# A change to a kernel

A Trainium2 kernel in Tile for eight cores. Each change is traced through the code before it is run; then its result is given, and at the end why.

## The reference

~~~python
import numpy as np
import jax
import jax.numpy as jnp
def _softmax(x, axis=-1):
    return jax.nn.softmax(x, axis=axis)
def _gelu(x):
    return jax.nn.gelu(x, approximate=True)
def _silu(x):
    return jax.nn.silu(x)
def _sigmoid(x):
    return jax.nn.sigmoid(x)
def _layernorm(x, axis=-1, eps=1e-05):
    m = jnp.mean(x, axis=axis, keepdims=True)
    v = jnp.var(x, axis=axis, keepdims=True)
    return (x - m) / jnp.sqrt(v + eps)
def _scatter_add(tgt, idx, src, axis=0):
    return tgt.at[idx].add(src)
def _segment_sum(src, seg, n):
    return jax.ops.segment_sum(src, seg, n)
kernel_name = 'mk_rec_standalone_d1_rec_r8_a2f685'
def setup_float32(seed: int=0):
    np.random.seed(seed)
    _w = jnp.asarray
    def _rec_inputs():
        import jax
        import jax.numpy as jnp
        _rk = jax.random.key(0)
        r_entity_idxs = jax.random.bernoulli(jax.random.fold_in(_rk, 1), 0.5, (1024, 12500)).astype(jnp.float32)
        return r_entity_idxs
    r_entity_idxs = _rec_inputs()
    def _L0_rec_setup():
        import jax, jax.numpy as jnp
        import numpy as np
        BATCH = 256
        N_ENTITIES = 12500
        LATENT = 128
        key = jax.random.key(0)
        k1, k2 = jax.random.split(key)
        entity_idxs = jax.random.randint(k1, (BATCH, N_ENTITIES), 0, 2).astype(jnp.float32)
        W = jax.random.normal(k2, (LATENT, N_ENTITIES), dtype=jnp.float32) * (1.0 / np.sqrt(N_ENTITIES))
        return {'entity_idxs': entity_idxs, 'W': W}
    _L0_rec_all = _L0_rec_setup()
    _L0_rec_in = {k: v for k, v in _L0_rec_all.items() if k in ('W',)}
    del _L0_rec_all
    return {'r_entity_idxs': r_entity_idxs, 'L0_rec_W': _L0_rec_in['W']}
def reference_float32(r_entity_idxs, L0_rec_W):
    import jax
    import jax.numpy as jnp
    def _L0_rec_ref(entity_idxs, W):
        import jax, jax.numpy as jnp
        import numpy as np
        BATCH = 256
        N_ENTITIES = 12500
        LATENT = 128
        entities = jnp.einsum('be,le->bl', entity_idxs, W)
        s = jnp.sum(entity_idxs, axis=1)
        s_safe = jnp.where(s != 0, s, 1.0)
        scale = jnp.where(s != 0, 1.0 / s_safe, 1.0)
        return entities * scale[:, None]
    y = _L0_rec_ref(r_entity_idxs, L0_rec_W)
    return y
_drawn_inputs = setup_float32
def setup_float32(seed=0):
    import zlib
    import numpy as np
    out = dict(_drawn_inputs(seed))
    spreads = {}
    factors = {}
    for name, (base, spread) in spreads.items():
        noise = np.random.default_rng([zlib.crc32(name.encode()), seed]).standard_normal(out[name].shape)
        drawn = base * np.exp(spread * noise) if base else spread * noise
        out[name] = jnp.asarray(drawn.astype(out[name].dtype))
    for name, factor in factors.items():
        out[name] = (out[name] * factor).astype(out[name].dtype)
    return out
def setup_inputs():
    return {k: jnp.asarray(v).astype(jnp.bfloat16) for k, v in setup_float32(0).items()}
def reference(**inputs):
    out = reference_float32(**{k: v.astype(jnp.float32) for k, v in inputs.items()})
    return jax.tree.map(lambda v: v.astype(jnp.bfloat16), out)
~~~

## The kernel

This version passes the check below.

~~~python
import concourse.bass as bass
from concourse import mybir
from concourse.libnrt import ArmIdentity
from concourse.masks import make_identity
from concourse.replica_groups import get_dma_mask_from_physical
BF = mybir.dt.bfloat16
F32 = mybir.dt.float32
U32 = mybir.dt.uint32
ALU = mybir.AluOpType
P = 128
E = 12500
CE = 1536
G = CE // 4
NB = 8
CB = G // 64
REM0 = 8 * CE
REM = E - REM0
LOADS = [(0, 4), (4, 8), (12, 4), (16, 4), (20, 4), (24, 4), (28, 4)]
NA = 3
R1 = 2 * NA
R2 = NB - R1
LEFT = {0: (6, 7), 1: (0, 3), 2: (1, 4), 3: (2, 5)}
GROUPS = [list(range(8))]
PE_, ACT_, POOL_, SP_, DVE_ = (
    mybir.EngineType.PE,
    mybir.EngineType.Activation,
    mybir.EngineType.Pool,
    mybir.EngineType.SP,
    mybir.EngineType.DVE,
)
def input_shard_spec():
    return {}
def kernel(tc, ins, outs):
    nc = tc.nc
    x, w, out = ins["r_entity_idxs"], ins["L0_rec_W"], outs[0]
    phys_of = {a.logical: a.pa for a in (ArmIdentity(k, n=128) for k in range(128))}
    def mask(src, dst):
        return get_dma_mask_from_physical(phys_of[src].phys, phys_of[dst].phys)
    def units(dst, ranks):
        return sum(mask(dst - dst % 8 + q, dst).bit_count() for q in ranks)
    with (
        tc.tile_pool(name="sb", bufs=1) as sb,
        tc.tile_pool(name="ps", bufs=1, space=bass.MemoryType.PSUM) as ps,
        tc.manual_schedule(engines={PE_, ACT_, DVE_, POOL_, SP_}),
    ):
        ident = sb.tile([P, P], BF, name="ident")
        wst = sb.tile([P, 4, G], BF, name="wst")
        wtr = sb.tile([P, CB, P], U32, name="wtr")
        wt1 = sb.tile([P, CB, 2, 129], BF, name="wt1")
        xst = [sb.tile([P, n, G], BF, name=f"xst{h0}") for h0, n in LOADS]
        def pieces(k):
            for t, (h0, n) in zip(xst, LOADS):
                a, b = max(h0, 4 * k), min(h0 + n, 4 * k + 4)
                if a < b:
                    yield t, a - h0, a - 4 * k, b - a
        xtr = [sb.tile([P, CB, P], U32, name=f"xtr{k}") for k in range(NB)]
        xl = sb.tile([P, 2, 256], BF, name="xl")
        wl = sb.tile([P, 256], BF, name="wl")
        xlt = sb.tile([P, 2, 2, P], BF, name="xlt")
        wlt = sb.tile([P, 2, 129], BF, name="wlt")
        part = [sb.tile([P, 130], BF, name=f"part{k}") for k in range(R1)]
        recv1 = sb.tile([P, 2, 9, 130], BF, name="recv1")
        recv2 = sb.tile([P, R2, 9, 130], BF, name="recv2")
        ygat = sb.tile([P, R1, P], BF, name="ygat")
        y1 = sb.tile([P, 2, P], BF, name="y1")
        y2 = sb.tile([P, R2, P], BF, name="y2")
        small = sb.tile([P, R2 + 2, 4], F32, name="small")
        part += [recv2[:, k, 7, :] for k in range(R2)]
        nc.vector.memset(wt1[:, :, :, 128:129], 1.0)
        nc.vector.memset(wlt[:, :, 128:129], 1.0)
        nc.vector.memset(recv1[:].bitcast(F32), 0.0)
        def rows(k, cols):
            if k < NA:
                return x[k * P : (k + 1) * P, cols]
            first, t = (NA, R1 - NA) if k < R1 else (R1, R2)
            return x[first * P : (first + t) * P, cols].rearrange("(p t) e -> t p e", t=t)[k - first]
        def load_piece(eng, r, k, j, h):
            eng.dma_start(
                out=xst[j][:, 4 * k + h - LOADS[j][0], :],
                in_=rows(k, slice(r * CE, (r + 1) * CE))[32 * h : 32 * (h + 1)].rearrange(
                    "i (g e) -> g i e", g=4
                ),
            )
        for arm in tc.SwitchCoreId([SP_, POOL_], n=128):
            r = arm.logical % 8
            c0 = r * CE
            def load(dst, src):
                for g in range(4):
                    nc.sync.dma_start(
                        out=dst[32 * g : 32 * g + 32, :, :],
                        in_=src(slice(c0 + g * G, c0 + (g + 1) * G)).rearrange(
                            "(h i) e -> i h e", i=32
                        ),
                    )
            for h in range(LOADS[0][1]):
                load_piece(nc.gpsimd, r, 0, 0, h)
            if r in LEFT:
                for j, k in enumerate(LEFT[r]):
                    nc.gpsimd.dma_start(out=xl[:, j, :], in_=rows(k, slice(E - 256, E)))
                nc.gpsimd.dma_start(out=wl[:], in_=w[:, E - 256 : E])
            else:
                nc.gpsimd.memset(xl[:].bitcast(F32), 0.0)
                nc.gpsimd.memset(wl[:].bitcast(F32), 0.0)
            load(wst[:], lambda c: w[:, c])
            for j in range(1, len(LOADS) - 1):
                h0, n = LOADS[j]
                if n == 8:
                    load(xst[j][:], lambda c: x[32 * h0 : 32 * (h0 + n), c])
                else:
                    load(xst[j][:], lambda c: rows(h0 // 4, c))
            for h in (1, 3):
                load_piece(nc.sync, r, NB - 1, len(LOADS) - 1, h)
        make_identity(nc, ident[:])
        def turn(dst, src, c0, c1):
            nc.vector.transpose(
                out=dst[:, c0:c1, :].rearrange("p c (h i) -> p h c i", i=32),
                in_=src.bitcast(U32)[:, :, 32 * c0 : 32 * c1],
            )
        for c in range(0, CB, 2):
            turn(wtr[:], wst[:], c, c + 2)
            nc.scalar.copy(
                out=wt1[:, c : c + 2, :, 0:128].rearrange("p c t l -> p c l t"),
                in_=wtr[:, c : c + 2, :].bitcast(BF).rearrange("p c (l t) -> p c l t", t=2),
            )
        def keep_busy(acc, n):
            for _ in range(n):
                nc.tensor.matmul(
                    acc[:],
                    lhsT=wtr[:, CB - 1, 0:64].bitcast(BF),
                    rhs=wtr[:, CB - 2 : CB, :].bitcast(BF).rearrange("p c e -> p (c e)"),
                    start=True,
                    stop=True,
                )
        def evac(dst, acc):
            nc.scalar.copy(out=dst[:, 0:128], in_=acc[:, 0:128])
            nc.scalar.copy(out=dst.bitcast(F32)[:, 64:65], in_=acc[:, 128:129])
        def turns(k, sizes=(4,), cuts=((0, CB),)):
            for t, a, b, m in pieces(k):
                assert m == sum(sizes), (k, m)
                h = 0
                for q, n in enumerate(sizes):
                    for c0, c1 in cuts if q == len(sizes) - 1 else [(0, CB)]:
                        turn(
                            xtr[k][:, :, 32 * h : 32 * (h + n)],
                            t[:, a + h : a + h + n, :],
                            c0,
                            c1,
                        )
                    h += n
        def product(k, acc):
            xb = xtr[k][:].bitcast(BF).rearrange("p c (b t) -> p c t b", t=2)
            for c in range(CB):
                for t in range(2):
                    nc.tensor.matmul(
                        acc[:, 0:129],
                        lhsT=xb[:, c, t, :],
                        rhs=wt1[:, c, t, :],
                        start=(c == 0 and t == 0),
                        stop=(c == CB - 1 and t == 1),
                    )
        sizes = [128, REM - 128]
        def left_turn():
            o = 256 - REM
            tp = ps.tile([P, 2, 3, P], BF, name="tp")
            for q, sz in enumerate(sizes):
                for j, t in enumerate((xl[:, 0, :], xl[:, 1, :], wl[:])):
                    nc.tensor.transpose(
                        tp[0:sz, q, j, :], t[:, o + q * P : o + q * P + sz], ident[:]
                    )
            for q, sz in enumerate(sizes):
                nc.scalar.copy(out=xlt[0:sz, q, :, :], in_=tp[0:sz, q, 0:2, :])
                nc.scalar.copy(out=wlt[0:sz, q, 0:128], in_=tp[0:sz, q, 2, :])
        accr = [ps.tile([P, 512], F32, name=f"accr{j}") for j in range(2)]
        def left():
            for j in range(2):
                for q, sz in enumerate(sizes):
                    nc.tensor.matmul(
                        accr[j][:, 0:129],
                        lhsT=xlt[0:sz, q, j, :],
                        rhs=wlt[0:sz, q, :],
                        start=q == 0,
                        stop=q == 1,
                    )
                evac(recv2[:, j, 8, :], accr[j])
                nc.scalar.copy(
                    out=recv1[:, j, 8, :].bitcast(F32)[:, 64:65], in_=accr[j][:, 128:129]
                )
        def fold(acc, srcs):
            for j, s in enumerate(srcs):
                nc.tensor.matmul(
                    acc[:, 0:128],
                    lhsT=ident[:],
                    rhs=s,
                    start=False,
                    stop=j == len(srcs) - 1,
                    skip_group_check=True,
                )
        def divisor(sm, got):
            nc.vector.reduce_sum(
                out=sm[:, 0:1],
                in_=got.bitcast(F32)[:, :, 64:65].rearrange("p r o -> p (r o)"),
                axis=mybir.AxisListType.X,
            )
            nc.vector.scalar_tensor_tensor(
                out=sm[:, 1:2],
                in0=sm[:, 0:1],
                scalar=0.0,
                in1=sm[:, 0:1],
                op0=ALU.is_equal,
                op1=ALU.add,
            )
            nc.vector.reciprocal(out=sm[:, 3:4], in_=sm[:, 1:2])
        with tc.collective(
            replica_groups=GROUPS, shared_outs=[recv1[:], recv2[:], ygat[:]], sems=8
        ) as cc:
            s1a, s1b, s3a, s3b, own, s26, s2near, s2far = cc.sems
            sent = [0] * 128
            def push(me, to, dst, src, sem):
                pa = phys_of[to]
                m = mask(me, to)
                sent[me] += m.bit_count()
                cc.remote_dma(
                    dst,
                    src,
                    remote_sem=sem,
                    local_sem=own,
                    dma_engine_mask=m,
                    pid=pa.pnc,
                    routing_id=pa.rid,
                )
            acc = [
                ps.tile([P, 512], F32, name=f"acc{k}", tag="acc", bufs=2)
                if k < R1
                else ps.tile([P, 512], F32, name=f"acc{k}")
                for k in range(NB)
            ]
            def row_block(k):
                if k:
                    turns(k)
                else:
                    turns(k, (1, 1, 1, 1), ((0, CB // 2), (CB // 2, CB)))
                product(k, acc[k])
                evac(part[k][:] if k < R1 else part[k], acc[k])
            def to_reducer(me, k):
                j, d = k // NA, k % NA + 1
                if me % 8 == d:
                    nc.gpsimd.tensor_copy(recv1[:, j, d, :], part[k][:])
                else:
                    push(me, me - me % 8 + d, recv1[:, j, me % 8, :], part[k][:], (s1a, s1b)[j])
            def peers(r):
                return [q for q in range(8) if q != r]
            keep_busy(acc[NB - 1], 4)
            row_block(0)
            row_block(1)
            for arm in tc.SwitchCoreId([POOL_], n=128):
                to_reducer(arm.logical, 0)
                to_reducer(arm.logical, 1)
                for h in (0, 2):
                    load_piece(nc.gpsimd, arm.logical % 8, NB - 1, len(LOADS) - 1, h)
            row_block(2)
            left_turn()
            row_block(3)
            left()
            for arm in tc.SwitchCoreId([POOL_], n=128):
                me, r = arm.logical, arm.logical % 8
                to_reducer(me, 2)
                to_reducer(me, 3)
                if 1 <= r <= NA:
                    cc.wait_inc(s1a, units(me, peers(r)), acquire=[recv1[:, 0, 0:8, :]])
            row_block(4)
            turns(5)
            fold(accr[0], [recv1[:, 0, j, 0:128] for j in range(8)])
            divisor(small[:, R2, :], recv1[:, 0])
            product(5, acc[5])
            nc.scalar.mul(y1[:, 0, :], accr[0][:, 0:128], small[:, R2, 3:4])
            evac(part[5][:], acc[5])
            turns(6, (4,), ((0, CB // 2), (CB // 2, CB)))
            product(6, acc[6])
            evac(part[6], acc[6])
            turns(7, (2, 2), ((0, 2), (2, 4), (4, CB)))
            product(7, acc[7])
            nc.scalar.copy(out=part[7][:, 0:128], in_=acc[7][:, 0:128])
            nc.vector.tensor_copy(part[7].bitcast(F32)[:, 64:65], acc[7][:, 128:129])
            def store(b, k0, src, n):
                nc.sync.dma_start(
                    out=out[k0 * P : (k0 + n) * P, :].rearrange(
                        "(p k) l -> p k l" if b else "(k p) l -> p k l", p=P
                    ),
                    in_=src,
                )
            for arm in tc.SwitchCoreId([PE_, ACT_, DVE_, POOL_, SP_], n=128):
                me, r = arm.logical, arm.logical % 8
                base = me - r
                to_reducer(me, 4)
                if 1 <= r <= NA:
                    push(me, base, ygat[:, r - 1, :], y1[:, 0, :], s3a)
                to_reducer(me, 5)
                if r:
                    push(me, base, recv2[:, 0, r - 1, :], part[6], s26)
                    push(me, base, recv2[:, 1, r - 1, :], part[7], s2far if r > 3 else s2near)
                if 1 <= r <= NA:
                    cc.wait_inc(s1b, units(me, peers(r)), acquire=[recv1[:, 1, 0:8, :]])
                    fold(accr[1], [recv1[:, 1, j, 0:128] for j in range(8)])
                    divisor(small[:, R2 + 1, :], recv1[:, 1])
                    nc.vector.tensor_scalar(
                        out=y1[:, 1, :],
                        in0=accr[1][:, 0:128],
                        scalar1=small[:, R2 + 1, 3:4],
                        scalar2=None,
                        op0=ALU.mult,
                    )
                    push(me, base, ygat[:, NA + r - 1, :], y1[:, 1, :], s3b)
                if not r:
                    cc.wait_inc(s3a, units(me, range(1, NA + 1)), acquire=[ygat[:, 0:NA, :]])
                    store(False, 0, ygat[:, 0:NA, :], NA)
                    cc.wait_inc(s26, units(me, peers(0)), acquire=[recv2[:, 0, 0:7, :]])
                    fold(acc[6], [recv2[:, 0, j, 0:128] for j in (8, *range(7))])
                    divisor(small[:, 0, :], recv2[:, 0])
                    nc.scalar.mul(y2[:, 0, :], acc[6][:, 0:128], small[:, 0, 3:4])
                    got, sm = recv2[:, 1], small[:, 1, :]
                    cc.wait_inc(s2near, units(me, [1, 2, 3]), acquire=[recv2[:, 1, 0:3, :]])
                    fold(acc[7], [got[:, j, 0:128] for j in (8, 0, 1, 2)])
                    nc.vector.reduce_sum(
                        out=sm[:, 2:3],
                        in_=got[:, 0:3, :].bitcast(F32)[:, :, 64:65].rearrange("p r o -> p (r o)"),
                        axis=mybir.AxisListType.X,
                    )
                    left_s = got[:, 8, :].bitcast(F32)[:, 64:65]
                    nc.vector.tensor_add(out=left_s, in0=left_s, in1=sm[:, 2:3])
                    cc.wait_inc(s2far, units(me, [4, 5, 6, 7]), acquire=[recv2[:, 1, 3:7, :]])
                    fold(acc[7], [got[:, j, 0:128] for j in range(3, 7)])
                    divisor(sm, recv2[:, 1, 3:9, :])
                    nc.scalar.mul(y2[:, 1, :], acc[7][:, 0:128], sm[:, 3:4])
                    cc.wait_inc(s3b, units(me, range(1, NA + 1)), acquire=[ygat[:, NA:, :]])
                    store(True, NA, ygat[:, NA:, :], NA)
                    store(True, R1, y2[:], R2)
                cc.wait_inc(own, sent[me], block_collective=True)
~~~

## The check

Each version is built for the chip and then run in the instruction-level simulator with its race detector on. The run must end, and the outputs must be finite and agree with the reference within bounds. A version can fail by a data race, a semaphore race, a deadlock, NaN or inf, wrong values, a read of memory that it has not written, or a refusal by the build. The simulator fills memory that was never written with NaN and refuses most reads of bytes that still belong to an earlier tile. Tile gives a tile its slot at its first write; tiles of one tag take their slots in the order in which the code first writes them, while other ready work may be reordered; a deadlock over slots is found when the kernel is built.

## Change 1, to the kernel above

~~~diff
--- before.py
+++ after.py
@@ -19,7 +19,7 @@
 NA = 3
 R1 = 2 * NA
 R2 = NB - R1
-LEFT = {0: (6, 7), 1: (0, 3), 2: (1, 4), 3: (2, 5)}
+LEFT = {0: (6, 7), 1: (0,), 2: (1,), 3: (2,), 4: (3,), 5: (4,), 6: (5,), 7: ()}
 GROUPS = [list(range(8))]
 PE_, ACT_, POOL_, SP_, DVE_ = (
     mybir.EngineType.PE,
@@ -64,11 +64,12 @@
         ygat = sb.tile([P, R1, P], BF, name="ygat")
         y1 = sb.tile([P, 2, P], BF, name="y1")
         y2 = sb.tile([P, R2, P], BF, name="y2")
+        four = sb.tile([P, 4], F32, name="four")
+        one = sb.tile([P, 1], F32, name="one")
         small = sb.tile([P, R2 + 2, 4], F32, name="small")
         part += [recv2[:, k, 7, :] for k in range(R2)]
         nc.vector.memset(wt1[:, :, :, 128:129], 1.0)
         nc.vector.memset(wlt[:, :, 128:129], 1.0)
-        nc.vector.memset(recv1[:].bitcast(F32), 0.0)
         def rows(k, cols):
             if k < NA:
                 return x[k * P : (k + 1) * P, cols]
@@ -94,12 +95,14 @@
                     )
             for h in range(LOADS[0][1]):
                 load_piece(nc.gpsimd, r, 0, 0, h)
-            if r in LEFT:
-                for j, k in enumerate(LEFT[r]):
-                    nc.gpsimd.dma_start(out=xl[:, j, :], in_=rows(k, slice(E - 256, E)))
+            for j in range(2):
+                if j < len(LEFT[r]):
+                    nc.gpsimd.dma_start(out=xl[:, j, :], in_=rows(LEFT[r][j], slice(E - 256, E)))
+                else:
+                    nc.gpsimd.memset(xl[:, j, :].bitcast(F32), 0.0)
+            if LEFT[r]:
                 nc.gpsimd.dma_start(out=wl[:], in_=w[:, E - 256 : E])
             else:
-                nc.gpsimd.memset(xl[:].bitcast(F32), 0.0)
                 nc.gpsimd.memset(wl[:].bitcast(F32), 0.0)
             load(wst[:], lambda c: w[:, c])
             for j in range(1, len(LOADS) - 1):
@@ -159,14 +162,15 @@
                         stop=(c == CB - 1 and t == 1),
                     )
         sizes = [128, REM - 128]
+        tp = ps.tile([P, 2, 3, P], BF, name="tp")
         def left_turn():
             o = 256 - REM
-            tp = ps.tile([P, 2, 3, P], BF, name="tp")
             for q, sz in enumerate(sizes):
                 for j, t in enumerate((xl[:, 0, :], xl[:, 1, :], wl[:])):
                     nc.tensor.transpose(
                         tp[0:sz, q, j, :], t[:, o + q * P : o + q * P + sz], ident[:]
                     )
+        def left_copy():
             for q, sz in enumerate(sizes):
                 nc.scalar.copy(out=xlt[0:sz, q, :, :], in_=tp[0:sz, q, 0:2, :])
                 nc.scalar.copy(out=wlt[0:sz, q, 0:128], in_=tp[0:sz, q, 2, :])
@@ -181,17 +185,18 @@
                         start=q == 0,
                         stop=q == 1,
                     )
+            nc.scalar.copy(
+                out=recv1[:, 0, 8, :].bitcast(F32)[:, 64:65], in_=accr[0][:, 128:129]
+            )
+            for j in range(2):
                 evac(recv2[:, j, 8, :], accr[j])
-                nc.scalar.copy(
-                    out=recv1[:, j, 8, :].bitcast(F32)[:, 64:65], in_=accr[j][:, 128:129]
-                )
-        def fold(acc, srcs):
+        def fold(acc, srcs, start=False):
             for j, s in enumerate(srcs):
                 nc.tensor.matmul(
                     acc[:, 0:128],
                     lhsT=ident[:],
                     rhs=s,
-                    start=False,
+                    start=start and j == 0,
                     stop=j == len(srcs) - 1,
                     skip_group_check=True,
                 )
@@ -260,27 +265,56 @@
             row_block(2)
             left_turn()
             row_block(3)
-            left()
+            left_copy()
             for arm in tc.SwitchCoreId([POOL_], n=128):
                 me, r = arm.logical, arm.logical % 8
                 to_reducer(me, 2)
                 to_reducer(me, 3)
+            row_block(4)
+            left()
+            turns(5)
+            product(5, acc[5])
+            evac(part[5][:], acc[5])
+            for arm in tc.SwitchCoreId([PE_, ACT_, POOL_], n=128):
+                me, r = arm.logical, arm.logical % 8
                 if 1 <= r <= NA:
                     cc.wait_inc(s1a, units(me, peers(r)), acquire=[recv1[:, 0, 0:8, :]])
-            row_block(4)
-            turns(5)
-            fold(accr[0], [recv1[:, 0, j, 0:128] for j in range(8)])
-            divisor(small[:, R2, :], recv1[:, 0])
-            product(5, acc[5])
-            nc.scalar.mul(y1[:, 0, :], accr[0][:, 0:128], small[:, R2, 3:4])
-            evac(part[5][:], acc[5])
+                    fold(accr[0], [recv1[:, 0, j, 0:128] for j in range(8)])
+                    t = small[:, R2, :]
+                    p = recv1[:, 0, :, :].bitcast(F32)[:, :, 64:65].rearrange("p r o -> p (r o)")
+                    nc.gpsimd.tensor_add(out=four[:], in0=p[:, 0:4], in1=p[:, 4:8])
+                    nc.gpsimd.tensor_add(out=four[:, 0:2], in0=four[:, 0:2], in1=four[:, 2:4])
+                    nc.gpsimd.tensor_scalar(
+                        out=t[:, 0:1],
+                        in0=four[:, 0:1],
+                        scalar1=four[:, 1:2],
+                        scalar2=p[:, 8:9],
+                        op0=ALU.add,
+                        op1=ALU.add,
+                    )
+                    nc.gpsimd.tensor_scalar(
+                        out=t[:, 1:2],
+                        in0=t[:, 0:1],
+                        scalar1=0.0,
+                        scalar2=t[:, 0:1],
+                        op0=ALU.is_equal,
+                        op1=ALU.add,
+                    )
+                    nc.gpsimd.tensor_tensor(
+                        out=t[:, 3:4], in0=one[:], in1=t[:, 1:2], op=ALU.divide
+                    )
+                    nc.scalar.mul(y1[:, 0, :], accr[0][:, 0:128], t[:, 3:4])
+                to_reducer(me, 4)
+                if r - NA - 1 in range(NA):
+                    push(me, me - NA, recv1[:, 1, 8, :], recv2[:, 0, 8, :], s1b)
+                if 1 <= r <= NA:
+                    push(me, me - r, ygat[:, r - 1, :], y1[:, 0, :], s3a)
             turns(6, (4,), ((0, CB // 2), (CB // 2, CB)))
             product(6, acc[6])
             evac(part[6], acc[6])
             turns(7, (2, 2), ((0, 2), (2, 4), (4, CB)))
             product(7, acc[7])
-            nc.scalar.copy(out=part[7][:, 0:128], in_=acc[7][:, 0:128])
-            nc.vector.tensor_copy(part[7].bitcast(F32)[:, 64:65], acc[7][:, 128:129])
+            evac(part[7], acc[7])
             def store(b, k0, src, n):
                 nc.sync.dma_start(
                     out=out[k0 * P : (k0 + n) * P, :].rearrange(
@@ -291,24 +325,15 @@
             for arm in tc.SwitchCoreId([PE_, ACT_, DVE_, POOL_, SP_], n=128):
                 me, r = arm.logical, arm.logical % 8
                 base = me - r
-                to_reducer(me, 4)
-                if 1 <= r <= NA:
-                    push(me, base, ygat[:, r - 1, :], y1[:, 0, :], s3a)
                 to_reducer(me, 5)
                 if r:
                     push(me, base, recv2[:, 0, r - 1, :], part[6], s26)
                     push(me, base, recv2[:, 1, r - 1, :], part[7], s2far if r > 3 else s2near)
                 if 1 <= r <= NA:
-                    cc.wait_inc(s1b, units(me, peers(r)), acquire=[recv1[:, 1, 0:8, :]])
-                    fold(accr[1], [recv1[:, 1, j, 0:128] for j in range(8)])
+                    cc.wait_inc(s1b, units(me, peers(r) + [r + NA]), acquire=[recv1[:, 1, :, :]])
                     divisor(small[:, R2 + 1, :], recv1[:, 1])
-                    nc.vector.tensor_scalar(
-                        out=y1[:, 1, :],
-                        in0=accr[1][:, 0:128],
-                        scalar1=small[:, R2 + 1, 3:4],
-                        scalar2=None,
-                        op0=ALU.mult,
-                    )
+                    fold(accr[1], [recv1[:, 1, j, 0:128] for j in range(9)], True)
+                    nc.scalar.mul(y1[:, 1, :], accr[1][:, 0:128], small[:, R2 + 1, 3:4])
                     push(me, base, ygat[:, NA + r - 1, :], y1[:, 1, :], s3b)
                 if not r:
                     cc.wait_inc(s3a, units(me, range(1, NA + 1)), acquire=[ygat[:, 0:NA, :]])
~~~

### Trace

1. The diff, in order.
 - `LEFT` now covers all eight ranks, at most two blocks each, rank 7 empty.
 - New SBUF tiles are `four` [128,4] F32 and `one` [128,1] F32. The memset of `recv1` goes.
 - The `xl`/`wl` loads become per-slot: a DMA or a zero memset.
 - `tp` is created earlier; `left_copy` is split from `left_turn`.
 - `left()` writes `recv1[:, 0, 8, :]` columns 128:130 from `accr[0]` only, then evacuates both accumulators to `recv2[:, j, 8, :]`. `fold` gains `start`.
 - The first reduction moves after block 5 into a `SwitchCoreId([PE_, ACT_, POOL_])`, with its divisor on GpSimd using `four`, `one` and `small`. Pushes of block 4 and of `y1[:, 0, :]` move there, and a push of the leftover to `recv1[:, 1, 8, :]` on `s1b` is added.
 - `part[7]` uses `evac`.
 - The second reduction waits for one more push, folds nine slots with start set, and scales on ScalarE.

2. Leftover coverage. Blocks 6 and 7 are on rank 0; block 0 on 1, 1 on 2, 2 on 3, 3 on 4, 4 on 5, 5 on 6. Reducers follow `d = k % NA + 1`: block 3 goes to rank 1, 4 to 2, 5 to 3. Rank 4 pushes to `me - NA` = 1, rank 5 to 2, rank 6 to 3. The map agrees, each block being counted once. For ranks 1 to 3 slot 0 is their own first-phase block, and slot 1 of `xl` is zero. Rank 7 has both slots and `wl` zeroed, so every byte that `left_turn` reads is written.

3. Does losing `nc.vector.memset(recv1[:].bitcast(F32), 0.0)` leave an unwritten read? Take rank 1. Slots `recv1[:, 0, 0:8, :]` get seven pushes plus its own `nc.gpsimd.tensor_copy(recv1[:, j, d, :], part[k][:])`, each of all 130 columns. Slot 8 of half 0 is read only as `p[:, 8:9]`, that is columns 128:130, which `left()` writes. Half 1 slots 0 to 7 arrive likewise, and slot 8 comes whole from rank 4's `recv2[:, 0, 8, :]`, written by `evac` in columns 0:128 and 128:130. The removed memset is covered.

4. Semaphore counts. `s1a` at rank 1 still expects seven peers, whose pushes of blocks 0, 1 and 2 (each block to its own reducer) precede the wait in Pool order. `s1b` expects `peers(r) + [r + NA]`: rank 4 appears twice for rank 1, once for its block and once for the leftover, and `units` sums the same mask that `push` uses. `own` uses `sent[me]`, which `push` updates, including the new push. The counts match.

5. Can the Pool wait on `s1a` before `to_reducer(me, 4)` make a cycle? Each rank's pushes of blocks 0 to 2 need only its own products, and they come before that wait in the Pool stream. No rank's first-phase push depends on another's later push, so the waits unwind.

6. PSUM. `tp` is 2*3*128*2 = 1536 bytes, one bank; `accr` two; `acc` tag two; `acc6` and `acc7` two. Seven of eight, as before. Moving `tp` alters no count. In `fold(accr[0], ...)` start stays False, onto the left product whose first matmul set start; nothing else begins a group in that bank in between. For `accr[1]`, start on j = 0 makes that matmul overwrite columns 0:128 of the old leftover product after `left()` has evacuated it; on ranks 1 to 3 that product is zero anyway, and slot 8 supplies the true one.

7. GpSimd operands. `four`, `small` and `recv1` are SBUF, so the Trainium skill's statement that GpSimd cannot reach PSUM is respected. The chain is per partition, and the skill says each Q7 core owns the same 16 partitions for ordinary work, so cores do not cross. Trip by trip: `four[:, 0:4]` = p0..p3 + p4..p7; `four[:, 0:2]` adds columns 2:4; `t[:, 0:1]` = four0 + four1 + p8; `t[:, 1:2]` = (s == 0) + s. All nine sums enter once. `four` is written whole before its first read. Whether the builder accepts `ALU.divide` there is not shown.

8. The last instruction is `nc.gpsimd.tensor_tensor(out=t[:, 3:4], in0=one[:], in1=t[:, 1:2], op=ALU.divide)`. Who writes `one`? Its only other line is `one = sb.tile([P, 1], F32, name="one")`. The remaining memsets at the top fill `wt1[:, :, :, 128:129]` and `wlt[:, :, 128:129]`; the Pool memsets fill `xl` and `wl`; `make_identity` fills `ident`. No memset, copy or DMA names `one`, and it is no view of another tile. By the rule that a tile gets its slot at its first write, `one` never has a written slot at all. The read stands in the arms of ranks 1, 2 and 3.

9. What would follow if the read went through: NaN divided by the sum is NaN in `t[:, 3:4]`, then `nc.scalar.mul(y1[:, 0, :], accr[0][:, 0:128], t[:, 3:4])` makes all of `y1[:, 0, :]` NaN, which goes to rank 0's `ygat` and the first 384 output rows. The unwritten read comes before that NaN.

10. Remaining places. `evac(part[7], acc[7])` puts both copies on ScalarE, same bytes as before. The ScalarE scale of `y1[:, 1, :]` reads PSUM and writes SBUF, legal. The move of `left()` after block 4 keeps it before the folds and the pushes that need it.

11. Weighing. The routing, counts and removed memset close. The one certain fault is the read of `one`, never written under any name, in the first reduction of three ranks. NaN in the output would be its consequence, and a refusal of the divide is only conceivable. The forecast is a read of unwritten memory.

Verdict before the run: it reads memory that it has not written, or goes out of bounds (chance of passing: 3 in 100).

### Result

The version was refused by the build.

~~~text
AssertionError: tensor_tensor on nc.gpsimd: divide with in0 dt.float32, in1 dt.float32 and out dt.float32 has no Pool-engine datapath: with a floating-point out the Pool engine runs only pow, or add, subtract and mult on floating-point inputs (neuron-cc: NCC_IBIR766 "the Pool engine only supports pow/add/subtract/mult for float TensorTensor", or NCC_IXCG966 / NCC_IXCG083 when in0 is a 32- or 64-bit integer); use nc.vector.tensor_tensor
~~~

## Trying a fix

The build refuses `nc.gpsimd.tensor_tensor(out=t[:, 3:4], in0=one[:], in1=t[:, 1:2], op=ALU.divide)`, which the change added. Both inputs and the output are float32 there, and the message allows the Pool engine only pow, add, subtract and mult in that case. This is the only `ALU.divide`. Step 7 left its acceptance open; step 8's unwritten `one` is a separate fault behind the refusal. A repair has to supply the reciprocal of `t[:, 1:2]` and write every operand. Raising the sum to the power -1 does so on Pool, with a constant tile that is filled at the top. `nc.vector.reciprocal` would also do, but it would bring VectorE back into the first reduction, which the change moved off it.

~~~diff
--- before.py
+++ after.py
@@ -66,9 +66,10 @@
         y2 = sb.tile([P, R2, P], BF, name="y2")
         four = sb.tile([P, 4], F32, name="four")
-        one = sb.tile([P, 1], F32, name="one")
+        minus_one = sb.tile([P, 1], F32, name="minus_one")
         small = sb.tile([P, R2 + 2, 4], F32, name="small")
         part += [recv2[:, k, 7, :] for k in range(R2)]
         nc.vector.memset(wt1[:, :, :, 128:129], 1.0)
         nc.vector.memset(wlt[:, :, 128:129], 1.0)
+        nc.vector.memset(minus_one[:], -1.0)
         def rows(k, cols):
             if k < NA:
@@ -302,5 +303,5 @@
                     )
                     nc.gpsimd.tensor_tensor(
-                        out=t[:, 3:4], in0=one[:], in1=t[:, 1:2], op=ALU.divide
+                        out=t[:, 3:4], in0=t[:, 1:2], in1=minus_one[:], op=ALU.pow
                     )
                     nc.scalar.mul(y1[:, 0, :], accr[0][:, 0:128], t[:, 3:4])
~~~

The power is an operation that the message itself allows, and the memset writes its exponent on every rank before use. The guarded sum is never zero, so the power -1 is finite and equals the reciprocal. The patch adds no semaphore count and no space beyond the tile already declared. The risks are the spelling `ALU.pow`, the order of its operands, and a fault in the moved reduction that the refusal hid. The routing and counts of the change add up, so passing is likely. Chance of passing: 83 in 100.

The patched version passed the check.

The run confirms that the build takes a float pow on Pool and that the outputs agree with the reference; the version was not run on a chip. The patch cures the refusal and keeps the whole first divisor on GpSimd, so no part of the change is given up. It mends the unwritten operand in the same step, so no run tested either mend alone. The code shows no other place to mend.

## Why change 1 failed

Each engine accepts only certain operations for given dtypes, and for this Pool `tensor_tensor` the build enforces this when the instruction is created, whatever the operand holds. For a Pool `tensor_tensor` the rule comes from the message. Before the change these lines were safe because `divisor` formed the quotient with `nc.vector.reciprocal` on VectorE, and no divide was asked of Pool.

On a chip. The build refuses this version, so no program exists and nothing reaches a chip.

The trace in hindsight. Step 7 went wrong. It checked that the operands lie in SBUF, then wrote "Whether the builder accepts `ALU.divide` there is not shown" and went on; step 11 called a refusal "only conceivable". The change puts a float divide on Pool where the passing kernel formed its divisor with `nc.vector.reciprocal`. That replacement was the place to doubt. The VectorE page of the Trainium skill describes hardware divide steps for Reciprocal, which is no evidence for a divide on GpSimd. This raises the doubt; the exact rule is in the message.

Step 8 is right that `one` is never written, and the patched version puts a tile filled at the top in its place. But the refusal of the divide is met first, when the instruction is created; the effect of the unwritten `one` was not run.

Steps 4 and 5 treat `cc.wait_inc(s1a, ...)` as a wait in the Pool stream. By default the call only announces the count and holds no engine. Each later access on that core to the acquired part of `recv1` waits, here the folds on TensorE and the Pool `tensor_add` that reads `p`. The conclusion that no cycle forms stands, since the pushes of blocks 0 to 2 come before those accesses.

To carry over. When a change moves arithmetic from VectorE to GpSimd, check each operation with its dtypes against what the Pool engine supports, since a float `tensor_tensor` divide is refused at build before any unwritten operand can be read.
